# A change to a kernel

A Trainium2 kernel in raw Bass. Each change is traced through the code before it is run; then its result is given, and at the end why.

## The inputs

From the reference program:

~~~python
kernel_name = 'mk_flamingo_gated_d1_seqx_r4_f1fa02'
~~~

The reference program's inputs, by name, type and shape:

~~~text
x: float32 [4, 512, 512]
ctx_2048: float32 [4, 512, 512]
g_xattn: float32 [1]
g_ffn: float32 [1]
L0_xattn_ln_w: float32 [512]
L0_xattn_ln_b: float32 [512]
L0_xattn_wq: float32 [2048, 512]
L0_xattn_wq_scale: float32 []
L0_xattn_q_in_scale: float32 [512]
L0_xattn_wqx: float32 [2048, 512]
L0_xattn_wqx_scale: float32 []
L0_xattn_qx_in_scale: float32 [512]
L0_xattn_wk: float32 [1024, 512]
L0_xattn_wk_scale: float32 []
L0_xattn_k_in_scale: float32 [512]
L0_xattn_wv: float32 [1024, 512]
L0_xattn_wv_scale: float32 []
L0_xattn_v_in_scale: float32 [512]
L0_xattn_w_kv_x: float32 [2048, 512]
L0_xattn_qln_w: float32 [128]
L0_xattn_qln_b: float32 [128]
L0_xattn_kln_w: float32 [128]
L0_xattn_kln_b: float32 [128]
L0_xattn_qxln_w: float32 [128]
L0_xattn_qxln_b: float32 [128]
L0_xattn_kxln_w: float32 [128]
L0_xattn_kxln_b: float32 [128]
L0_xattn_wproj: float32 [512, 4096]
L0_xattn_proj_w_scale: float32 []
L0_xattn_proj_in_scale: float32 []
L0_xattn_proj_smooth: float32 [4096]
L0_ffn_w_gate_up: float32 [4096, 512]
L0_ffn_w_down: float32 [512, 2048]
~~~

## The kernel

This version passes the check below. Parts that the changes do not touch are left out, as marked.

~~~python
from contextlib import ExitStack
import concourse.bass as bass
from concourse import mybir
ALU = mybir.AluOpType
ACT = mybir.ActivationFunctionType
AX = mybir.AxisListType.X
F32 = mybir.dt.float32
F16 = mybir.dt.float16
# ... lines 9 to 15 stand in the diff
NT = NB * 4
NIT = NB * NG
SLOTS = 16
NSLOT = NIT * SLOTS
NHC = NIT * 4
VSCALE = 2.0 ** -11
XSCALE = 2.0 ** -14
PSCALE = 2.0 ** 11
HEAD_VEC = [0, 0, 1, 1, 2, 3]
HEAD_ORDER = [4, 0, 1, 5, 2, 3]
FIRST, PAST = -26, NSLOT + 20
PVLAG = 9
PVS = ((0, 1), (2, 3), (), ())
GEMM_AT = 7
# ... lines 30 to 39 stand in the diff
    "rstd": (10,),
    "norm": (13, 14, 15, 16),
    "turn": (20, 36, 52, 60),
# ... lines 43 to 51 stand in the diff
SPLIT = (23, 29)
COLS = [(0, 256, 0), (256, 512, 1), (512, 640, 2), (640, 768, 3)]
def tiles_at(n):
    it, j = divmod(n - GEMM_AT + 2 * SLOTS, SLOTS)
# ... lines 56 to 59 left out
        it, j = divmod(n - HEADS_AT[o] + SLOTS, SLOTS)
# ... lines 61 to 63 left out
def prep_at(n):
    out = []
    for kt in range(4):
        it, j = divmod(n - PREP_HI[kt] + 2 * SLOTS, SLOTS)
        if j == 0 and 0 < it < NG:
            out.append((it, kt))
    return out
def kv_at(n, what):
    it, j = divmod(n - KV_AT[what] + 2 * SLOTS, SLOTS)
    return [it] if j == 0 and 0 < it < NG else []
def x_steps(n, what):
    b, at = divmod(n, NG * SLOTS)
    if not 0 <= b < NB - 1:
        return []
    return [(b + 1, t) for t, when in enumerate(X_AT[what]) if when == at]
def out_at(n):
    hc, t = divmod(n - PVLAG, 4)
    return [hc] if 0 <= hc < NHC and t == 1 else []
# ... lines 82 to 86 left out
SUMS = [("sum", "wgu", j, j) for j in range(32)] + [("sum", "wd", j, 32 + j) for j in range(16)]
SPLITS = [("split", "wp", j, j) for j in range(32)]
JOBS = [t for i in range(16) for t in SUMS[3 * i:3 * i + 3] + SPLITS[2 * i:2 * i + 2]]
JOBS += [("scale", None, 0, 0)]
JOBS += [("tern", "wgu", j, j) for j in range(32)] + [("tern", "wd", j, 32 + j) for j in range(16)]
K0 = 5 * NG
# ... lines 93 to 104 stand in the diff
    store, summed = {}, {}
    def up(name, m):
        count[name] = count.get(name, 0) + (16 if name.startswith(("l_st", "raw")) else 1)
        value[name, m] = count[name]
    for k in range(K0):
        up(f"raw_ld{k % 2}", k)
    for m, (what, _, _, _) in enumerate(JOBS):
        i = (K0 + m) % 2
        before[m] = (store.get(i), summed.get(i))
        if what != "scale":
# ... lines 115 to 121 left out
        elif what == "split":
# ... lines 123 to 126 left out
JV, JB = job_tables()
def ring_tables():
    order = []
    for n in range(FIRST, PAST):
# ... lines 131 to 136 stand in the diff
BANK, OLDER = ring_tables()
def xy_value(b, kt, v):
# ... lines 139 to 145 left out
    def wait_ge(self, sem, value):
        if value > self.passed.get(sem, 0):
            self.passed[sem] = value
            self.e.wait_ge(self.sems[sem], value)
    def done(self, instruction):
        self.links += 1
        instruction.then_inc(self.sems[self.name], 1)
        self.e.wait_ge(self.sems[self.name], self.links)
SEMS = (
# ... lines 155 to 165 stand in the diff
    ws = nc.dram_tensor("ws", (NG, 128, 8192), F16, kind="Internal").ap()
    catd = nc.dram_tensor("catd", (NB, 128, 32, S), F16, kind="Internal").ap()
    wpld = nc.dram_tensor("wpld", (128, 32, 512), F16, kind="Internal").ap()
    wgt = nc.dram_tensor("wgt", (128, 32, 512), BF16, kind="Internal").ap()
    wdt = nc.dram_tensor("wdt", (128, 16, 512), BF16, kind="Internal").ap()
    with ExitStack() as top:
        psum = top.enter_context(nc.psum_tensor("psum", [128, 8, 512], F32))
        def sbt(stack, name, shape, dt):
# ... lines 174 to 180 stand in the diff
        ratio, rins = c("ratio", [128, 4, 4]), c("rins", [128, 4, 4])
        ysc, ybi = c("ysc", [128, 4, 4]), c("ybi", [128, 4, 4])
# ... lines 183 to 187 left out
        hr2 = c("hr2", [128, 4])
        aco = c("aco", [128, 32])
# ... lines 190 to 195 stand in the diff
        cmx, wmx = c("cmx", [128, 4, 2]), c("wmx", [128, 8, 2])
        cfa, wfa = c("cfa", [128, 4]), c("wfa", [128, 8])
        kfac = [c(f"kfac{i}", [128, 4]) for i in range(4)]
        cpt = c("cpt", [128, 4])
        lsum, flag = c("lsum", [128, 35]), c("flag", [128, 1], mybir.dt.int32)
        raw = [c(f"raw{i}", [128, 1024]) for i in range(2)]
# ... lines 202 to 209 left out
        xh = [a(f"xh{i}", [128, 4, 6, 128]) for i in range(2)]
        ast, bst = [a(f"ast{i}", [128, 2, 6]) for i in range(2)], [a(f"bst{i}", [128, 6]) for i in range(2)]
        ars, brs = [a(f"ars{i}", [128, 2, 4]) for i in range(2)], [a(f"brs{i}", [128, 2, 2]) for i in range(2)]
# ... lines 213 to 219 left out
        psm, prs = a("psm", [128, 8]), a("prs", [128, 8])
# ... lines 221 to 223 left out
        phase_b = ExitStack()
        bb = lambda name, shape, dt=F32: sbt(phase_b, name, shape, dt)
# ... lines 226 to 231 stand in the diff
        sl = [bb(f"sl{i}", [128, 512]) for i in range(2)]
        fo = [bb(f"fo{i}", [128, 512]) for i in range(2)]
        wpl = bb("wpl", [128, 32, 512], F16)
        wds = bb("wds", [128, 16, 512], BF16)
        hh = bb("hh", [128, 2048])
        hq = bb("hq", [128, 2048], BF16)
        hqt = [bb(f"hqt{i}", [128, 16, 128], BF16) for i in range(2)]
# ... lines 239 to 241 left out
        xr2 = [raw[i][:, 0:512] for i in range(2)]
        late_src = {"wgu": wgu, "wd": wd, "wp": wp}
        SB = lambda n: psum[:, n % 4, :]
        OB = psum[:, 4, :]
        PJ = psum[:, 0, :]
        TR = psum[:, 1, :].bitcast(BF16)
# ... lines 248 to 253 stand in the diff
            b, g = divmod(it, NG)
            return it, s, b, s // 2 * 16 + g * 2 + s % 2
# ... lines 256 to 258 left out
        def attention_over(q):
            for name, value in (("pv", NHC), ("o_q", NHC), ("lo", NSLOT), ("hi", NSLOT), ("exp", NSLOT),
                                ("vx_lo", NIT * 4), ("hd_lo", NIT * 6), ("a_n", NIT * 4), ("b_n", NIT * 4),
# ... lines 262 to 272 left out
        def sp_program(handle):
# ... lines 274 to 281 left out
            def load_raw(it, kt):
                k = it * 5 + kt
                q.wait_ge("w_dn", k - 1)
                src = wkv[it] if kt == 4 else w4[it][:, kt * 768:(kt + 1) * 768]
# ... lines 286 to 407 left out
        def pe_program(handle):
            q = Queue(handle, "pe_own", s)
            e = q.e
            def free_bank(use):
                if use in OLDER:
                    kind, i = OLDER[use]
                    if kind == "A":
                        q.wait_ge("a_n", i + 1)
                    elif kind == "B":
                        q.wait_ge("vx_lo", i + 1)
# ... lines 418 to 425 stand in the diff
                    free_bank(("X", 4 * b + kt))
                q.wait_ge("const", 96)
                for t in range(4):
                    q.wait_ge("x_n", 4 * b + t + 1)
                    ins = e.transpose(bank[:, t * 128:(t + 1) * 128], xt[:, t, kt * 128:(kt + 1) * 128], idf[:])
                ins.then_inc(s["x_tr"], 1)
            def gemm(it, tt, part):
# ... lines 433 to 449 left out
                bank = psum[:, BANK["A" if part < 2 else "B", n], :]
                ts = slice(tt * 128, (tt + 1) * 128)
                if part < 3:
                    for v, o0, c0, c1 in ([(0, 0, 0, 256)], [(1, 256, 256, 512)],
                                          [(2, 0, 512, 640), (3, 128, 640, 768)])[part]:
                        for kt in range(4):
                            for h in range(2):
                                ins = e.matmul(bank[:, o0:o0 + c1 - c0], xv[:, v, kt * 512 + tt * 128:kt * 512 + (tt + 1) * 128],
# ... lines 458 to 484 left out
            def pv(hc, t):
# ... lines 486 to 491 left out
                src, v = pt[hc % 2], vx[it % 3] if att else vs[it % 3]
                for k, (u, w) in enumerate(((0, 0), (0, 1), (1, 0))):
                    ins = e.matmul(OB, v[:, t, u, :], src[:, w, t, :], start=t == 0 and k == 0, stop=t == 3 and k == 2)
# ... lines 495 to 497 left out
            def project(T, k0, k1):
                u = T // 2
                rows = cat[u % 2][:, :, T % 2 * 128:(T % 2 + 1) * 128]
                if k0 == 0:
                    q.wait_ge(f"cat_ld{u % 2}", 16 * (u // 2 + 1))
                    q.wait_ge("x1", T)
                    if T == 0:
                        q.wait_ge("l_hi", JV["l_hi", LAST_SPLIT])
                        q.wait_ge("flag", 1)
                        flag_value.append(e.value_load(flag[0:1, 0:1], min_val=0, max_val=1))
# ... lines 508 to 511 left out
                with e.If(flag_value[0] != 0):
                    e.wait_ge(s["wpl_ld"], 16)
                    for kt in range(32):
# ... lines 515 to 520 stand in the diff
                    ins = e.transpose(TR[:, kt * 128:(kt + 1) * 128], h1b[:, kt * 128:(kt + 1) * 128], idb[:])
                ins.then_inc(s["h1_tr"], 1)
            def gate_up(T, k):
                n = T * 4 + k
                pa, pu = AB[n % 2]
                q.wait_ge("h1t", T + 1)
                q.wait_ge("wg_ld", 32)
                q.wait_ge("hh", n - 1)
                for dst, c0 in ((pa, k * 512), (pu, 2048 + k * 512)):
                    for kt in range(4):
                        ins = e.matmul(dst, h1t[T % 2][:, kt, :], wgs[:, kt, c0:c0 + 512], start=kt == 0, stop=kt == 3)
                ins.then_inc(s["gu"], 1)
            def turn_h2(T, half_):
                n = T * 2 + half_
                q.wait_ge("hq", n + 1)
                q.wait_ge("hqt", n)
                for k in range(8):
                    c0 = half_ * 1024 + k * 128
                    ins = e.transpose(TR2[:, k * 128:(k + 1) * 128], hq[:, c0:c0 + 128], idb[:])
                ins.then_inc(s["h2_tr"], 1)
            def down(T):
                q.wait_ge("hqt", T * 2 + 2)
                q.wait_ge("wd_ld", 16)
                q.wait_ge("fin", T)
                for k in range(16):
                    ins = e.matmul(DN, hqt[T % 2][:, k, :], wds[:, k, :], start=k == 0, stop=k == 15)
# ... lines 547 to 552 stand in the diff
                hc, t = divmod(n - PVLAG, 4)
                if 0 <= hc < NHC:
                    for u in PVS[t]:
                        pv(hc, u)
                for it, tt, half in tiles_at(n):
                    gemm(it, tt, 2 * half)
                    gemm(it, tt, 2 * half + 1)
                for it, o in heads_at(n):
# ... lines 561 to 566 stand in the diff
                    project(0, EARLY[k], EARLY[k + 1])
            for T in range(NT + 2):
                if T == 0:
                    project(T, 31, 32)
                elif T < NT:
# ... lines 572 to 584 left out
                if T == 0:
# ... lines 586 to 588 left out
                    q.wait_ge("a_n", NIT * 4)
                    q.wait_ge("b_n", NIT * 4)
# ... lines 591 to 593 left out
                if 0 < T < NT:
                    turn_h1(T)
# ... lines 596 to 603 stand in the diff
            def ctx_part(b, kt):
                q.wait_ge("ctx_ld", 16 * (b + 1))
                q.wait_ge("cxp", b)
                e.tensor_reduce(cpt[:, kt:kt + 1], xt[:, kt, :], AX, ALU.max,
                                apply_absolute_value=True).then_inc(s["cx_pt"], 1)
            def ctx_max(b):
# ... lines 610 to 616 stand in the diff
                                       ALU.mult, ALU.subtract).then_inc(s["cx_lo"], 1)
            def group_factors(it):
                b, g = divmod(it, NG)
                f = kfac[it % 4]
                q.wait_ge("cxf", b + 1)
                q.wait_ge("wxf", g + 1)
                q.wait_ge("b_rs", (it - 3) * 4)
                q.wait_ge("o_y", (it - 3) * 4)
                q.done(e.tensor_scalar(f[:, 0:1], cmx[:, b, 1:2], wmx[:, g, 1:2], 2.0 ** -20, ALU.mult, ALU.mult))
                q.done(e.reciprocal(f[:, 1:2], f[:, 0:1]))
                q.done(e.tensor_scalar(f[:, 1:2], f[:, 1:2], (EPS * D) ** 0.5, None, ALU.mult))
# ... lines 628 to 633 stand in the diff
                for c0, c1, v in COLS:
                    q.wait_ge("w_hi", (it * 4 + kt) * 4 + v + 1)
                    ins = e.scalar_tensor_tensor(wb[i][:, 1, kt, c0:c1], r[:, c0:c1], ratio[:, v, kt:kt + 1],
                                                 wb[i][:, 0, kt, c0:c1], ALU.mult, ALU.subtract)
                ins.then_inc(s["w_dn"], 1)
            def kv_part(it):
                k = it * 5 + 4
                q.wait_ge(f"raw_ld{k % 2}", JV[f"raw_ld{k % 2}", k])
# ... lines 642 to 648 stand in the diff
                e.scalar_tensor_tensor(wkvb[i][:, 1], raw[k % 2][:].rearrange("p (k n) -> p k n", k=4),
                                       wfa[:, it:it + 1], wkvb[i][:, 0], ALU.mult, ALU.subtract).then_inc(s["w_dn"], 1)
# ... lines 651 to 656 left out
            def x_norm(b, t):
                q.wait_ge("x_rs", b + 1)
                e.tensor_scalar(xt[:, t, :], xt[:, t, :], xmv[:, t, 0:1], xr[:, t, 3:4],
                                ALU.subtract, ALU.mult).then_inc(s["x_n"], 1)
# ... lines 661 to 666 left out
            def x_quant(b, k):
                part, step = divmod(k, 5)
                v, half_ = divmod(part, 2)
                src = xq[b % 2][:, v, half_ * 1024:(half_ + 1) * 1024]
# ... lines 671 to 685 left out
            def x_quant_first(v):
                q.wait_ge("xy", xy_value(0, 3, v))
                src = xq[0][:, v, :]
                tmp = pt[0][:, 0].rearrange("p t s -> p (t s)").bitcast(BF16)
                to_e4m3(src, tmp, src.bitcast(F16)).then_inc(s["x_q"], 1)
            def v_lo(it, tt):
                n, ix = it * 4 + tt, it % 3
                bank = psum[:, BANK["B", n], :]
# ... lines 694 to 698 left out
            def stats_a(it, tt):
# ... lines 700 to 702 left out
                bank = psum[:, BANK["A", n], :].rearrange("p (a h i) -> p a i h", a=2, h=2)
                e.bn_stats(ast[n % 2][:, 0, :], bank[:, 0])
                e.bn_stats(ast[n % 2][:, 1, :], bank[:, 1]).then_inc(s["a_st"], 1)
            def stats_b(it, tt):
# ... lines 707 to 709 left out
                bank = psum[:, BANK["B", n], :].rearrange("p (h i) -> p i h", h=2)
                e.bn_stats(bst[n % 2][:], bank[:, 0:128, :]).then_inc(s["b_st"], 1)
# ... lines 712 to 735 stand in the diff
                e.tensor_reduce(nmx[:, n % 8:n % 8 + 1], SB(n), AX, ALU.max, negate=True).then_inc(s["mx"], 1)
            def recip(n):
                k = slice(n % 8, n % 8 + 1)
                q.wait_ge("exp", n + 1)
                e.reciprocal(psm[:, k], psm[:, k]).then_inc(s["rc"], 1)
            def lo(n):
                k = n % 4
                q.wait_ge("hi", n + 1)
                e.scalar_tensor_tensor(pp[k][:, 1, :], SB(n), prs[:, n % 8:n % 8 + 1], pp[k][:, 0, :],
                                       ALU.mult, ALU.subtract).then_inc(s["lo"], 1)
            def out_step(pair, step):
# ... lines 747 to 749 left out
                if step == 0:
                    ins = e.tensor_scalar(y, y, 448.0, -448.0, ALU.min, ALU.max)
                elif step == 1:
                    q.wait_ge("o_q", 2 * pair)
                    ins = e.tensor_scalar(tmp.bitcast(U16), y.bitcast(U16), 0x7F80, None, ALU.bitwise_and)
                elif step == 2:
                    ins = e.tensor_scalar(tmp, tmp, 24.0, 0.375, ALU.mult, ALU.max)
                else:
                    ins = e.tensor_tensor(y, y, tmp, ALU.add)
                ins.then_inc(s["o_w"], 1)
            def job(m):
                what, src, j, _ = JOBS[m]
# ... lines 762 to 776 left out
                else:
                    q.wait_ge("l_hi", JV["l_hi", m])
                    if stored is not None:
                        q.wait_ge(f"l_st{i}", JV[f"l_st{i}", stored])
                        q.wait_ge("l_ab", JV["l_ab", summed])
                    e.tensor_tensor(o.bitcast(F16)[:, 0:512], f, wps[:, j, :], ALU.subtract).then_inc(s["l_lo"], 1)
            def weight_sums():
                q.wait_ge("l_sum", JV["l_sum", LAST_SUM])
                q.done(e.tensor_reduce(wsc[:, 0:1], wsum[:, 0:32], AX, ALU.add))
                e.tensor_reduce(wsc[:, 1:2], wsum[:, 32:48], AX, ALU.add).then_inc(s["l_r"], 1)
# ... lines 787 to 800 stand in the diff
                q.wait_ge(f"x2_ld{T % 2}", 16 * (T // 2 + 1))
                q.wait_ge("fin", T - 2)
                e.scalar_tensor_tensor(xx[:], PJ, cproj[:], xr2[T % 2], ALU.mult, ALU.add).then_inc(s["x1"], 1)
                q.wait_ge("x1", T + 1)
                q.done(e.bn_stats(fst[:], xx[:]))
                e.bn_aggr(fmv[:], fst[:]).then_inc(s["f_mv"], 1)
                q.wait_ge("f_rs", T + 1)
                q.done(e.tensor_scalar(h1[:], xx[:], fmv[:, 0:1], frs[:, 1:2], ALU.subtract, ALU.mult))
                q.done(e.tensor_reduce(m[:, 0:1], h1[:], AX, ALU.max, apply_absolute_value=True))
# ... lines 810 to 815 left out
                e.tensor_scalar(h1b[:], h1[:], MAGIC, 127.0, ALU.subtract, ALU.min).then_inc(s["h1b"], 1)
            def gate(T, k):
                n = T * 4 + k
                m, cols = am[T % 3], slice(k * 512, (k + 1) * 512)
# ... lines 820 to 829 left out
            def quant_h(T):
# ... lines 831 to 837 left out
                for half_ in range(2):
                    part = slice(half_ * 1024, (half_ + 1) * 1024)
                    e.tensor_scalar(hh[:, part], hh[:, part], m[:, 1:2], MAGIC, ALU.mult, ALU.add).then_inc(s["h2m"], 1)
                for half_ in range(2):
                    part = slice(half_ * 1024, (half_ + 1) * 1024)
                    q.wait_ge("h2m", 2 * T + half_ + 1)
                    q.wait_ge("h2_tr", (T - 1) * 2 + half_ + 1)
                    e.tensor_scalar(hq[:, part], hh[:, part], MAGIC, 127.0, ALU.subtract, ALU.min).then_inc(s["hq"], 1)
                e.tensor_scalar(m[:, 3:4], m[:, 2:3], tg[:, 1:2], None, ALU.mult).then_inc(s["m3"], 1)
            def finish(T):
                q.wait_ge("dn", T + 1)
                q.wait_ge("m3", T + 1)
                q.wait_ge(f"o_st{T % 2}", 16 * (T // 2))
                e.scalar_tensor_tensor(fo[T % 2][:], DN, am2[T % 3][:, 3:4], x1[T % 3][:],
                                       ALU.mult, ALU.add).then_inc(s["fin"], 1)
# ... lines 853 to 858 stand in the diff
            e.tensor_tensor(cproj[:], scal_s[:, 4:5], scal_s[:, 5:6], ALU.mult)
            e.tensor_reduce(ha[:], hln_s[:].rearrange("p a (b o) -> p (a b) o", o=1), AX, ALU.max,
                            apply_absolute_value=True).then_inc(s["pre_v"], 1)
# ... lines 862 to 869 stand in the diff
            hmv2 = hm[:].rearrange("p (a b) -> p a b", b=2)
            e.tensor_tensor(cv[:], scal_s[:, 0:4], rcm[:], ALU.mult)
            e.scalar_tensor_tensor(hm2[:], hmv2[:, :, 0], float(D) ** 0.5, hmv2[:, :, 1], ALU.mult, ALU.add)
# ... lines 873 to 882 left out
            for t in range(4):
                x_norm(0, t)
# ... lines 885 to 892 stand in the diff
            q.wait_ge("pre_f", 1)
# ... lines 894 to 912 stand in the diff
            for n in range(FIRST, PAST):
                ph, j = divmod(n, SLOTS)
                if 0 <= n - 1 < NSLOT:
                    recip(n - 1)
                if 0 <= n < NSLOT:
                    row_max(n)
                if 0 <= n - 2 < NSLOT:
                    lo(n - 2)
# ... lines 921 to 931 left out
                for k, step in enumerate(("clip", "field", "step", "add")):
                    for pair in pairs_at(n, OUT_AT[step]):
# ... lines 934 to 941 stand in the diff
                    kv_lo(it)
                if j == FACTORS_AT and 0 < ph + 2 < NIT:
                    group_factors(ph + 2)
                for b, t in x_steps(n, "stats"):
                    x_stats(b, t)
                for b, t in x_steps(n, "norm"):
                    x_norm(b, t)
                for b, k in x_steps(n, "quant"):
                    x_quant(b, k)
                for b, kt in x_steps(n, "bound"):
                    ctx_part(b, kt)
                for b, _ in x_steps(n, "cxp"):
                    ctx_max(b)
                for b, _ in x_steps(n, "cxf"):
# ... lines 956 to 972 stand in the diff
                if T >= 2:
                    finish(T - 2)
# ... lines 975 to 978 left out
        def act_program(handle):
# ... lines 980 to 988 left out
            def v_hi(it, tt):
                n, ix = it * 4 + tt, it % 3
                bank = psum[:, BANK["B", n], :]
# ... lines 992 to 994 left out
                e.activation(vx[ix][:, tt, 0, :], bank[:, 384:512], ACT.Copy, scale=XSCALE).then_inc(s["vh"], 1)
            def head_y(it, o):
# ... lines 997 to 1000 left out
                e.activation(y32[n % 2][:], psum[:, BANK["T", n], :], ACT.Identity, bias=hb[:, vec:vec + 1],
                             scale=hw[:, vec:vec + 1]).then_inc(s["y32"], 1)
            def exps(n):
                k = slice(n % 8, n % 8 + 1)
# ... lines 1005 to 1010 stand in the diff
                e.activation(pp[n % 4][:, 0, :], SB(n), ACT.Copy, scale=prs[:, n % 8:n % 8 + 1]).then_inc(s["hi"], 1)
            def o_out(hc):
                it, k, _, ft = out_place(hc)
                q.wait_ge("pv", hc + 1)
                q.wait_ge(f"cat_st{hc // 2 % 3}", 16 * (hc // 6))
                f = kfac[it % 4][:, k:k + 1] if k >= 2 else aco[:, ft:ft + 1]
                q.wait_ge("gf", it + 1)
                e.activation(cy[hc // 2 % 3][:, hc % 2 * 512:(hc % 2 + 1) * 512], OB, ACT.Copy,
                             scale=f).then_inc(s["o_y"], 1)
            def job(m):
                what, _, j, col = JOBS[m]
                i = (K0 + m) % 2
                f, o = raw[i][:, 0:512], raw[i][:, 512:1024]
                if what == "sum":
                    q.wait_ge(f"raw_ld{i}", JV[f"raw_ld{i}", K0 + m])
                    e.activation(f, f, ACT.Abs, accum_out=wsum[:, col:col + 1]).then_inc(s["l_sum"], 1)
                elif what == "split":
                    q.wait_ge("l_lo", JV["l_lo", m])
                    e.activation(f, o.bitcast(F16)[:, 0:512], ACT.Abs, accum_out=lsum[:, j:j + 1]).then_inc(s["l_ab"], 1)
            q.wait_ge("const", 96)
            e.activation(tg[:], scal_s[:, 6:8], ACT.Tanh).then_inc(s["pre_a"], 1)
            for v in range(4):
                for kt in range(4):
# ... lines 1034 to 1043 stand in the diff
                for it, o in heads_at(n - 1):
                    head_y(it, o)
                for b, kt in x_steps(n - 1, "turn"):
                    x_turned(b, kt, 0)
                    x_turned(b, kt, 1)
# ... lines 1049 to 1056 stand in the diff
            def copy_h1(T):
                q.wait_ge("h1_tr", T + 1)
                q.wait_ge("gu", (T - 2) * 4 + 4)
                e.activation(h1t[T % 2][:].rearrange("p k t -> p (k t)"), TR[:, 0:512], ACT.Copy).then_inc(s["h1t"], 1)
            def silu(T, k):
                n = T * 4 + k
                q.wait_ge("gu", n + 1)
                q.wait_ge("hh", n - 1)
                e.activation(sl[n % 2][:], AB[n % 2][0], ACT.Silu, scale=am[T % 3][:, 2:3]).then_inc(s["sl"], 1)
            def copy_h2(T, half_):
                n = T * 2 + half_
                q.wait_ge("h2_tr", n + 1)
# ... lines 1069 to 1082 left out
                if 0 < T < NT:
                    copy_h1(T)
# ... lines 1085 to 1093 stand in the diff
                e.tensor_scalar(ctxh[:, 0, kt, :], xt[:, kt, :], cfa[:, b:b + 1], 1.0,
                                ALU.mult, ALU.mult).then_inc(s["cx_hi"], 1)
            def prep_w(it, kt):
                k, i = it * 5 + kt, it % 2
                r = raw[k % 2]
                q.wait_ge(f"raw_ld{k % 2}", JV[f"raw_ld{k % 2}", k])
# ... lines 1100 to 1105 stand in the diff
            def kv_hi(it):
                k, i = it * 5 + 4, it % 2
# ... lines 1108 to 1113 stand in the diff
                v, m = xmv[:, :, 1], mhalf[:, 0:4]
                r = [xr[:, :, k] for k in range(4)]
                q.wait_ge("x_mv", 4 * b + 4)
                q.wait_ge("pre_h", 1)
                q.wait_ge("x_n", 4 * b)
                q.done(e.tensor_scalar(r[0], v, 1.0, EPS, ALU.mult, ALU.add))
# ... lines 1120 to 1150 left out
            def head_lo(it, o):
                j, n = HEAD_ORDER[o], it * 6 + o
# ... lines 1153 to 1164 stand in the diff
                q.wait_ge("o_w", hc // 2 * 4 + 4)
                e.tensor_tensor(y.bitcast(F16), y, tmp, ALU.subtract).then_inc(s["o_q"], 1)
            def job(m):
                what, _, j, _ = JOBS[m]
                i = (K0 + m) % 2
                if what == "split":
                    q.wait_ge(f"raw_ld{i}", JV[f"raw_ld{i}", K0 + m])
                    e.tensor_scalar(wps[:, j, :], raw[i][:, 0:512], 1.0, 1.0, ALU.mult, ALU.mult).then_inc(s["l_hi"], 1)
            q.wait_ge("pre_v", 1)
            q.done(e.partition_all_reduce(rcm[:], cm[:], 128, RMAX))
            e.partition_all_reduce(hm[:], ha[:], 128, RMAX).then_inc(s["pre_p"], 1)
            x_rstd(0)
            q.wait_ge("pre_r", 1)
# ... lines 1178 to 1191 stand in the diff
                    else:
                        rstd_b(it, tt)
# ... lines 1194 to 1196 left out
                for k in range(2):
                    for pair in pairs_at(n, OUT_AT["sub"][k]):
# ... lines 1199 to 1222 stand in the diff
                q.done(e.tensor_scalar(frs[:, 0:1], fmv[:, 1:2], 1.0, EPS, ALU.mult, ALU.add))
                e.tensor_tensor(frs[:, 1:2], frs[:, 0:1], mhalf[:, 0:1], ALU.pow).then_inc(s["f_rs"], 1)
# ... lines 1225 to 1272 left out
~~~

## The check

Each version is built for the chip and then run in the instruction-level simulator with its race detector on. The run must end, and the outputs must be finite and agree with the reference within bounds. A version can fail by a data race, a semaphore race, a deadlock, NaN or inf, wrong values, a read of memory that it has not written, or a refusal by the build. The simulator fills memory that was never written with NaN and refuses most reads of bytes that still belong to an earlier tile.

## Change 1, to the kernel above

~~~diff
--- before.py
+++ after.py
@@ -9,7 +9,6 @@
 BF16 = mybir.dt.bfloat16
 U16 = mybir.dt.uint16
 RMAX = bass.bass_isa.ReduceOp.max
-RADD = bass.bass_isa.ReduceOp.add
 EPS = 1e-5
 MAGIC = 12582912.0
 NB, S, DM, D, NG = 4, 512, 512, 128, 8
@@ -30,10 +29,12 @@
 TILES = ((0, 0), (0, 1), (1, 0), (1, 1), (2, 0), (2, 1), (3, 0), (3, 1))
 HEADS_AT = (9, 12, 14, 16, 18, 22)
 FACTORS_AT = 7
-PREP_HI = (-8, -5, -2, 1)
-KV_AT = {"part": 3, "whole": 4, "fac": 6, "hi": 6, "lo": 7}
+PREP_HI = (-10, -6, -4, -1)
+KV_AT = {"part": 2, "spread": 3, "whole": 4, "fac": 5, "hi": 5, "lo": 6}
 OUT_AT = {"clip": 17, "field": 18, "step": 19, "add": 20, "sub": (21, 23), "store": 26}
-JOBS_FROM = 92
+JOBS_FROM, TERN_FROM = 92, 309
+SCALE_AT = {"sum": 303, "whole": 308, "fac": 310}
+FLAG_AT = {"sum": 306, "whole": 324, "fac": 326}
 X_AT = {
     "load": (1,),
     "stats": (4, 6, 8, 10),
@@ -43,9 +44,10 @@
     "ctx": (62,),
     "quant": tuple(range(62, 102)),
     "bound": (70, 72, 74, 76),
-    "cxp": (78,),
-    "cxw": (79,),
-    "cxf": (82,),
+    "cxp": (82,),
+    "cxs": (83,),
+    "cxw": (84,),
+    "cxf": (86,),
     "parts": (102, 102, 103, 103),
 }
 EARLY = (0, 8, 16, 24, 31)
@@ -93,12 +95,12 @@
 LAST_SPLIT = max(m for m, job in enumerate(JOBS) if job[0] == "split")
 LAST_SUM = max(m for m, job in enumerate(JOBS) if job[0] == "sum")
 def job_slots():
-    at = {JOBS_FROM + m * 8 // 3: m for m in range(len(JOBS))}
+    scale = JOBS.index(("scale", None, 0, 0))
+    at = {JOBS_FROM + m * 8 // 3: m for m in range(scale)}
+    at.update({TERN_FROM + (m - scale) * 8 // 3: m for m in range(scale, len(JOBS))})
     at[JOBS_FROM - 4] = -1
     return at
 JOB_AT = job_slots()
-SCALE_AT = [n for n, m in JOB_AT.items() if m >= 0 and JOBS[m][0] == "scale"][0]
-FLAG_AT = [n for n, m in JOB_AT.items() if m == LAST_SPLIT][0] + 4
 def job_tables():
     value, before = {}, {}
     count = {}
@@ -131,6 +133,8 @@
         order += [("AB"[half], it * 4 + tt) for it, tt, half in tiles_at(n)]
         order += [("T", it * 6 + o) for it, o in heads_at(n)]
         order += [("X", 4 * b + kt) for b, kt in x_steps(n, "turn")]
+        order += [("W", it) for it in kv_at(n, "whole")] + [("C", b) for b, _ in x_steps(n, "cxw")]
+        order += [("S", 0)] * (n == SCALE_AT["whole"]) + [("F", 0)] * (n == FLAG_AT["whole"])
     bank = {use: 5 + i % 3 for i, use in enumerate(order)}
     older = {use: order[i - 3] for i, use in enumerate(order) if i >= 3}
     return bank, older
@@ -155,11 +159,11 @@
     "const x_ld ctx_ld w_ld0 w_ld1 raw_ld0 raw_ld1 w_st0 w_st1 cat_st0 cat_st1 cat_st2 l_st0 l_st1 "
     "wg_ld wd_ld wpl_ld cat_ld0 cat_ld1 x2_ld0 x2_ld1 o_st0 o_st1 "
     "pre_v pre_p pre_a pre_h pre_r pre_f pre_w const_ready x_mv x_rs x_n x_tr xy x_w x_q "
-    "cx_pt cxp cxw cxf cx_hi cx_lo wxp wxw wxf wx_hi w_hi w_dn gf "
+    "cx_pt cxp cxs cxw cxf cx_hi cx_lo wxp wxs wxw wxf wx_hi wm wc w_hi w_dn gf "
     "ga gb vh vx_lo a_st b_st a_rs b_rs a_n b_n hd_tr y32 hd_hi hd_lo "
     "scores mx exp rc sc hi lo tr0 tr1 tr2 tr3 pv o_y o_w o_q "
     "l_sum l_r l_ar l_sc l_t2 l_hi l_lo l_ab l_fr l_fa flag "
-    "pj x1 f_mv f_rs h1b h1_tr h1t gu sl hh hx h2m hq m3 h2_tr hqt dn fin "
+    "id_b pj x1 f_mv f_rs h1b h1_tr h1t gu sl hh hx h2m hq m3 h2_tr hqt dn fin "
     "pe_own dve_own act_own pool_own sp_own"
 ).split()
 def flamingo(nc, x, ctx, w4, wkv, lnp, insc, hln, smooth, scal, wp, wgu, wd, ident, out):
@@ -174,7 +178,7 @@
             return stack.enter_context(nc.sbuf_tensor(name, shape, dt))
         c = lambda name, shape, dt=F32: sbt(top, name, shape, dt)
         idf = c("idf", [128, 128])
-        idb = c("idb", [128, 128], BF16)
+        ones, spread = c("ones", [128, 128]), c("spread", [128, 2, 128])
         lnp_s, insc_s, hln_s = c("lnp_s", [128, 8]), c("insc_s", [128, 4, 4]), c("hln_s", [128, 4, 2])
         smo_s, scal_s = c("smo_s", [128, 32]), c("scal_s", [128, 8])
         cm, rcm = c("cm", [128, 4]), c("rcm", [128, 4])
@@ -190,6 +194,7 @@
         tg, cproj = c("tg", [128, 2]), c("cproj", [128, 1])
         wsum = c("wsum", [128, 48])
         wsc = c("wsc", [128, 8])
+        wmean = c("wmean", [128, 2, 5])
         wbt = c("wbt", [128, 2, 8192], F16)
         xqt = c("xqt", [128, 2, 4, 2048], BF16)
         wps = c("wps", [128, 32, 512], F16)
@@ -226,6 +231,7 @@
         x1 = [bb(f"x1_{i}", [128, 512]) for i in range(3)]
         h1 = bb("h1", [128, 512])
         h1b = bb("h1b", [128, 512], BF16)
+        idb = bb("idb", [128, 128], BF16)
         h1t = [bb(f"h1t{i}", [128, 4, 128], BF16) for i in range(2)]
         fst, fmv, frs = bb("fst", [128, 6]), bb("fmv", [128, 2]), bb("frs", [128, 8])
         am, am2 = [bb(f"am{i}", [128, 4]) for i in range(3)], [bb(f"am2_{i}", [128, 8]) for i in range(3)]
@@ -248,6 +254,8 @@
         DN = psum[:, 2, :]
         AB = [(psum[:, 3, :], psum[:, 4, :]), (psum[:, 5, :], psum[:, 6, :])]
         TR2 = psum[:, 7, :].bitcast(BF16)
+        WBANK = lambda it: psum[:, BANK["W", it] if it else 4, 0:128]
+        CBANK = lambda b: psum[:, BANK["C", b] if b else 4, 128:256]
         XBANK = lambda b, kt: psum[:, BANK["X", 4 * b + kt], :] if b > 0 else psum[:, kt, :]
         def out_place(hc):
             it, s = divmod(hc, 4)
@@ -418,8 +426,35 @@
                         q.wait_ge("b_n", i + 1)
                     elif kind == "T":
                         q.wait_ge("y32", i + 1)
+                    elif kind == "X":
+                        q.wait_ge("xy", 4 * i + 4)
+                    elif kind == "W":
+                        q.wait_ge("wxf", i + 1)
+                    elif kind == "C":
+                        q.wait_ge("cxf", i + 1)
                     else:
-                        q.wait_ge("xy", 4 * i + 4)
+                        q.wait_ge("l_sc" if kind == "S" else "flag", 1)
+            def w_whole(it):
+                if it:
+                    free_bank(("W", it))
+                q.wait_ge("wxs", it + 1)
+                e.matmul(WBANK(it), ones[:], spread[:, 0, :], start=True, stop=True).then_inc(s["wxw"], 1)
+            def c_whole(b):
+                if b:
+                    free_bank(("C", b))
+                else:
+                    q.wait_ge("wxf", 1)
+                q.wait_ge("cxs", b + 1)
+                e.matmul(CBANK(b), ones[:], spread[:, 1, :], start=True, stop=True).then_inc(s["cxw"], 1)
+            def scale_whole():
+                free_bank(("S", 0))
+                q.wait_ge("l_r", 1)
+                e.matmul(psum[:, BANK["S", 0], 0:2], ones[:], wsc[:, 0:2], start=True, stop=True).then_inc(s["l_ar"], 1)
+            def flag_whole():
+                free_bank(("F", 0))
+                q.wait_ge("l_fr", 1)
+                e.matmul(psum[:, BANK["F", 0], 0:1], ones[:], lsum[:, 32:33], start=True,
+                         stop=True).then_inc(s["l_fa"], 1)
             def x_turn(b, kt):
                 bank = XBANK(b, kt)
                 if b > 0:
@@ -515,6 +550,7 @@
                         e.matmul(PJ, rows[:, kt, :], wpl[:, kt, :], start=False, stop=False)
                 e.matmul(PJ, rows[:, 31, :], wps[:, 31, :], start=False, stop=True).then_inc(s["pj"], 1)
             def turn_h1(T):
+                q.wait_ge("id_b", 1)
                 q.wait_ge("h1b", T + 1)
                 q.wait_ge("h1t", T)
                 for kt in range(4):
@@ -547,6 +583,8 @@
                 ins.then_inc(s["dn"], 1)
             for kt in range(4):
                 x_turn(0, kt)
+            w_whole(0)
+            c_whole(0)
             for n in range(FIRST, PAST):
                 if 0 <= n < NSLOT:
                     scores(n)
@@ -561,6 +599,14 @@
                     head(it, o)
                 for b, kt in x_steps(n, "turn"):
                     x_turn(b, kt)
+                for it in kv_at(n, "whole"):
+                    w_whole(it)
+                for b, _ in x_steps(n, "cxw"):
+                    c_whole(b)
+                if n == SCALE_AT["whole"]:
+                    scale_whole()
+                if n == FLAG_AT["whole"]:
+                    flag_whole()
                 k = n - NSLOT - 2
                 if 0 <= k < len(EARLY) - 1:
                     q.wait_ge("lo", NSLOT)
@@ -596,8 +642,9 @@
         def dve_program(handle):
             q = Queue(handle, "dve_own", s)
             e = q.e
-            def factor(whole, fac, kind, n):
+            def factor(bank, whole, fac, kind, n):
                 q.wait_ge(kind + "w", n + 1)
+                q.done(e.tensor_reduce(whole, bank, AX, ALU.max))
                 q.done(e.tensor_scalar(whole, whole, 1e-30, None, ALU.max))
                 q.done(e.reciprocal(fac, whole))
                 e.tensor_scalar(fac, fac, 1024.0, None, ALU.mult).then_inc(s[kind + "f"], 1)
@@ -610,7 +657,7 @@
                 q.wait_ge("cx_pt", 4 * b + 4)
                 e.tensor_reduce(cmx[:, b, 0:1], cpt[:], AX, ALU.max, apply_absolute_value=True).then_inc(s["cxp"], 1)
             def ctx_factor(b):
-                factor(cmx[:, b, 1:2], cfa[:, b:b + 1], "cx", b)
+                factor(CBANK(b), cmx[:, b, 1:2], cfa[:, b:b + 1], "cx", b)
             def ctx_lo(b, kt):
                 q.wait_ge("cx_hi", 4 * b + kt + 1)
                 e.scalar_tensor_tensor(ctxh[:, 1, kt, :], xt[:, kt, :], cfa[:, b:b + 1], ctxh[:, 0, kt, :],
@@ -628,6 +675,15 @@
                 e.tensor_tensor(eps6[it % 4][:, 5:6], f[:, 1:2], f[:, 1:2], ALU.mult)
                 e.tensor_scalar(f[:, 2:4], aco[:, 16 + 2 * g:18 + 2 * g], f[:, 0:1], 8.0,
                                 ALU.mult, ALU.mult).then_inc(s["gf"], 1)
+            def head_means(it, kt):
+                k = it * 5 + kt
+                r, h = raw[k % 2], 4 if kt == 4 else 5
+                src = r[:].rearrange("p (k n) -> p k n", k=4)[:, :, 0:128] if kt == 4 else \
+                    r[:, 0:640].rearrange("p (k n) -> p k n", k=5)
+                q.wait_ge(f"raw_ld{k % 2}", JV[f"raw_ld{k % 2}", k])
+                q.wait_ge("wc", k - 1)
+                q.done(e.tensor_reduce(wmean[:, k % 2, 0:h], src, AX, ALU.add))
+                e.tensor_scalar(wmean[:, k % 2, 0:h], wmean[:, k % 2, 0:h], 1.0 / D, None, ALU.mult).then_inc(s["wm"], 1)
             def prep_w(it, kt):
                 k, i = it * 5 + kt, it % 2
                 r = raw[k % 2]
@@ -642,7 +698,7 @@
                 e.tensor_reduce(wmx[:, it, 0:1], raw[k % 2][:], AX, ALU.max,
                                 apply_absolute_value=True).then_inc(s["wxp"], 1)
             def kv_factor(it):
-                factor(wmx[:, it, 1:2], wfa[:, it:it + 1], "wx", it)
+                factor(WBANK(it), wmx[:, it, 1:2], wfa[:, it:it + 1], "wx", it)
             def kv_lo(it):
                 k, i = it * 5 + 4, it % 2
                 q.wait_ge("wx_hi", it + 1)
@@ -712,24 +768,19 @@
             def norm_a(it, tt):
                 n = it * 4 + tt
                 q.wait_ge("a_rs", n + 1)
-                q.wait_ge("a_st", n + 1)
                 q.wait_ge("hd_tr", (it - 1) * 6)
-                for j in range(4):
-                    mean = ast[n % 2][:, j // 2, j % 2 * 3 + 1:j % 2 * 3 + 2]
-                    ins = e.tensor_scalar(xh[it % 2][:, tt, j, :], psum[:, BANK["A", n], j * 128:(j + 1) * 128],
-                                          mean, ars[n % 2][:, 1, j:j + 1], ALU.subtract, ALU.mult)
-                ins.then_inc(s["a_n"], 1)
+                e.tensor_tensor(xh[it % 2][:, tt, 0:4, :], psum[:, BANK["A", n], :].rearrange("p (h i) -> p h i", h=4),
+                                ars[n % 2][:, 1, :].unsqueeze(2).broadcast_to([128, 4, 128]),
+                                ALU.mult).then_inc(s["a_n"], 1)
             def norm_b(it, tt):
                 n = it * 4 + tt
                 q.wait_ge("vh", n + 1)
                 q.wait_ge("b_rs", n + 1)
-                q.wait_ge("b_st", n + 1)
                 q.wait_ge("hd_tr", (it - 1) * 6)
-                for j in range(2):
-                    ins = e.tensor_scalar(xh[it % 2][:, tt, 4 + j, :], psum[:, BANK["B", n], j * 256:j * 256 + 128],
-                                          bst[n % 2][:, j * 3 + 1:j * 3 + 2], brs[n % 2][:, 1, j:j + 1],
-                                          ALU.subtract, ALU.mult)
-                ins.then_inc(s["b_n"], 1)
+                e.tensor_tensor(xh[it % 2][:, tt, 4:6, :],
+                                psum[:, BANK["B", n], :].rearrange("p (h i) -> p h i", h=2)[:, :, 0:128],
+                                brs[n % 2][:, 1, :].unsqueeze(2).broadcast_to([128, 2, 128]),
+                                ALU.mult).then_inc(s["b_n"], 1)
             def row_max(n):
                 q.wait_ge("scores", n + 1)
                 q.wait_ge("exp", n - 7)
@@ -787,14 +838,14 @@
             def weight_scales():
                 q.wait_ge("l_ar", 1)
                 for k, size in ((4, 4096 * 512), (5, 2048 * 512)):
-                    q.done(e.tensor_scalar(wsc[:, k:k + 1], wsc[:, k - 2:k - 1], 1.0 / size, EPS, ALU.mult, ALU.max))
+                    q.done(e.tensor_scalar(wsc[:, k:k + 1], psum[:, BANK["S", 0], k - 4:k - 3], 1.0 / size, EPS, ALU.mult, ALU.max))
                 e.reciprocal(wsc[:, 6:8], wsc[:, 4:6]).then_inc(s["l_sc"], 1)
             def low_sum():
                 q.wait_ge("l_ab", JV["l_ab", LAST_SPLIT])
                 e.tensor_reduce(lsum[:, 32:33], lsum[:, 0:32], AX, ALU.add).then_inc(s["l_fr"], 1)
             def low_flag():
                 q.wait_ge("l_fa", 1)
-                e.tensor_scalar(flag[:], lsum[:, 33:34], 0.0, None, ALU.not_equal).then_inc(s["flag"], 1)
+                e.tensor_scalar(flag[:], psum[:, BANK["F", 0], 0:1], 0.0, None, ALU.not_equal).then_inc(s["flag"], 1)
             def residual(T):
                 xx, m = x1[T % 3], am[T % 3]
                 q.wait_ge("pj", T + 1)
@@ -853,6 +904,7 @@
             q.wait_ge("const", 96)
             e.memset(mhalf[:], -0.5)
             e.memset(root[:], 0.5)
+            e.memset(ones[:], 1.0)
             e.tensor_reduce(cm[:], insc_s[:], AX, ALU.max, apply_absolute_value=True)
             e.reciprocal(rins[:], insc_s[:])
             e.reciprocal(aco[:], smo_s[:])
@@ -862,8 +914,8 @@
             q.wait_ge("pre_v", 1)
             for v in range(4):
                 e.tensor_tensor(ysc[:, v, :], rins[:, v, :], lnp_s[:, 0:4], ALU.mult)
-                e.tensor_tensor(ybi[:, v, :], rins[:, v, :], lnp_s[:, 4:8], ALU.mult)
-            e.tensor_copy(idb[:], idf[:]).then_inc(s["pre_h"], 1)
+                ins = e.tensor_tensor(ybi[:, v, :], rins[:, v, :], lnp_s[:, 4:8], ALU.mult)
+            ins.then_inc(s["pre_h"], 1)
             for t in range(4):
                 x_stats(0, t)
             q.wait_ge("pre_p", 1)
@@ -885,8 +937,9 @@
             q.wait_ge("const_ready", 1)
             e.tensor_tensor(hr2[:, 0:2], hf[:, 0:2], hm2[:, 2:4], ALU.mult)
             e.tensor_tensor(hr2[:, 2:4], hf[:, 2:4], hm2[:, 0:2], ALU.mult).then_inc(s["pre_r"], 1)
-            prep_w(0, 0)
-            prep_w(0, 1)
+            for kt in range(4):
+                head_means(0, kt)
+                prep_w(0, kt)
             for col, v in ((0, 0), (1, 0), (2, 1), (3, 1), (4, 2)):
                 for i in range(4):
                     e.tensor_scalar(eps6[i][:, col:col + 1], cv2[:, v:v + 1], EPS * D, None, ALU.mult)
@@ -894,19 +947,18 @@
             q.done(e.tensor_scalar(hf[:], hf[:], float(D) ** -0.25, None, ALU.mult))
             e.scalar_tensor_tensor(hw[:], hln_s[:, :, 0], float(D) ** 0.5, hf[:], ALU.mult, ALU.mult)
             e.tensor_tensor(hb[:], hln_s[:, :, 1], hf[:], ALU.mult).then_inc(s["pre_w"], 1)
-            x_quant_first(0)
-            prep_w(0, 2)
-            prep_w(0, 3)
-            x_quant_first(1)
-            x_quant_first(2)
             kv_part(0)
-            kv_factor(0)
-            kv_lo(0)
-            x_quant_first(3)
+            head_means(0, 4)
             for kt in range(4):
                 ctx_part(0, kt)
             ctx_max(0)
+            x_quant_first(0)
+            x_quant_first(1)
+            kv_factor(0)
             ctx_factor(0)
+            x_quant_first(2)
+            kv_lo(0)
+            x_quant_first(3)
             for kt in range(4):
                 ctx_lo(0, kt)
             group_factors(0)
@@ -934,8 +986,11 @@
                         out_step(pair, k)
                 for it, kt in prep_at(n - 1):
                     prep_w(it, kt)
+                for it, kt in prep_at(n + 1):
+                    head_means(it, kt)
                 for it in kv_at(n, "part"):
                     kv_part(it)
+                    head_means(it, 4)
                 for it in kv_at(n, "fac"):
                     kv_factor(it)
                 for it in kv_at(n, "lo"):
@@ -956,17 +1011,18 @@
                     ctx_factor(b)
                 for b, kt in x_steps(n - 1, "parts"):
                     ctx_lo(b, kt)
-                if n == SCALE_AT:
+                if n == SCALE_AT["sum"]:
                     weight_sums()
-                if n == SCALE_AT + 3:
+                if n == SCALE_AT["fac"]:
                     weight_scales()
-                if n == FLAG_AT:
+                if n == FLAG_AT["sum"]:
                     low_sum()
-                if n == FLAG_AT + 3:
+                if n == FLAG_AT["fac"]:
                     low_flag()
                 if JOB_AT.get(n - 1, -1) >= 0:
                     job(JOB_AT[n - 1])
             weights_over(q)
+            e.tensor_copy(idb[:], idf[:]).then_inc(s["id_b"], 1)
             for T in range(NT + 2):
                 if T < NT:
                     residual(T)
@@ -1005,6 +1061,11 @@
                 q.wait_ge("mx", n + 1)
                 q.wait_ge("sc", n - 7)
                 e.activation(SB(n), SB(n), ACT.Exp, bias=nmx[:, k], accum_out=psm[:, k]).then_inc(s["exp"], 1)
+            def scale(n):
+                k = slice(n % 8, n % 8 + 1)
+                q.wait_ge("rc", n + 1)
+                q.wait_ge("lo", n - 7)
+                e.activation(prs[:, k], psm[:, k], ACT.Copy, scale=PSCALE).then_inc(s["sc"], 1)
             def hi(n):
                 q.wait_ge("sc", n + 1)
                 q.wait_ge(f"tr{n % 4}", 16 * (n // 4))
@@ -1034,10 +1095,14 @@
                     x_turned(0, kt, v)
             q.wait_ge("pre_w", 1)
             for n in range(FIRST, PAST):
+                if 0 <= n - 1 < NSLOT:
+                    scale(n - 1)
                 if 0 <= n < NSLOT:
                     exps(n)
                 if 0 <= n - 1 < NSLOT:
                     hi(n - 1)
+                for hc in out_at(n):
+                    o_out(hc)
                 for it, tt, half in tiles_at(n - 1):
                     if half == 1:
                         v_hi(it, tt)
@@ -1049,8 +1114,6 @@
                 for b, kt in x_steps(n - 2, "turn"):
                     x_turned(b, kt, 2)
                     x_turned(b, kt, 3)
-                for hc in out_at(n - 1):
-                    o_out(hc)
                 if JOB_AT.get(n - 2, -1) >= 0:
                     job(JOB_AT[n - 2])
             weights_over(q)
@@ -1085,9 +1148,23 @@
         def pool_program(handle):
             q = Queue(handle, "pool_own", s)
             e = q.e
-            def whole_max(part, whole, kind, n):
-                q.wait_ge(kind + "p", n + 1)
-                e.partition_all_reduce(whole, part, 128, RMAX).then_inc(s[kind + "w"], 1)
+            def w_spread(it):
+                q.wait_ge("wxp", it + 1)
+                q.wait_ge("wxw", it)
+                e.tensor_scalar(spread[:, 0, :], idf[:], wmx[:, it, 0:1], 1.0, ALU.mult, ALU.mult).then_inc(s["wxs"], 1)
+            def c_spread(b):
+                q.wait_ge("cxp", b + 1)
+                q.wait_ge("cxw", b)
+                e.tensor_scalar(spread[:, 1, :], idf[:], cmx[:, b, 0:1], 1.0, ALU.mult, ALU.mult).then_inc(s["cxs"], 1)
+            def center(it, kt):
+                k = it * 5 + kt
+                r, h = raw[k % 2], 4 if kt == 4 else 5
+                cols = r[:].rearrange("p (k n) -> p k n", k=4)[:, :, 0:128] if kt == 4 else \
+                    r[:, 0:640].rearrange("p (k n) -> p k n", k=5)
+                q.wait_ge("wm", k + 1)
+                e.tensor_tensor(cols, cols, wmean[:, k % 2, 0:h].unsqueeze(2).broadcast_to([128, h, 128]),
+                                ALU.subtract).then_inc(s["wc"], 1)
+                q.wait_ge("wc", k + 1)
             def ctx_hi(b, kt):
                 q.wait_ge("cxf", b + 1)
                 q.wait_ge("gb", b * NG * 4)
@@ -1100,6 +1177,7 @@
                 q.wait_ge("gb", (it - 1) * 4)
                 q.wait_ge(f"w_st{i}", 16 * (it // 2))
                 q.wait_ge("const_ready", 1)
+                center(it, kt)
                 for c0, c1, v in COLS:
                     e.tensor_scalar(wb[i][:, 0, kt, c0:c1], r[:, c0:c1], ratio[:, v, kt:kt + 1], 1.0,
                                     ALU.mult, ALU.mult).then_inc(s["w_hi"], 1)
@@ -1108,6 +1186,7 @@
                 q.wait_ge("wxf", it + 1)
                 q.wait_ge("gb", (it - 1) * 4)
                 q.wait_ge(f"w_st{i}", 16 * (it // 2))
+                center(it, 4)
                 e.tensor_scalar(wkvb[i][:, 0], raw[k % 2][:].rearrange("p (k n) -> p k n", k=4), wfa[:, it:it + 1], 1.0,
                                 ALU.mult, ALU.mult).then_inc(s["wx_hi"], 1)
             def x_rstd(b):
@@ -1153,12 +1232,6 @@
                 q.wait_ge("hd_hi", n + 1)
                 e.tensor_tensor(qk[it % 2][:, j, 1, :], y32[n % 2][:], qk[it % 2][:, j, 0, :],
                                 ALU.subtract).then_inc(s["hd_lo"], 1)
-            def scale(n):
-                k = slice(n % 8, n % 8 + 1)
-                q.wait_ge("rc", n + 1)
-                q.wait_ge("hi", n - 7)
-                q.wait_ge("lo", n - 7)
-                e.tensor_scalar(prs[:, k], psm[:, k], PSCALE, 1.0, ALU.mult, ALU.mult).then_inc(s["sc"], 1)
             def out_sub(hc):
                 half_ = slice(hc % 2 * 512, (hc % 2 + 1) * 512)
                 y, tmp = cy[hc // 2 % 3][:, half_], cc[:, half_]
@@ -1178,14 +1251,12 @@
             e.tensor_tensor(hf[:], hr2[:], root[:], ALU.pow).then_inc(s["pre_f"], 1)
             for kt in range(4):
                 prep_w(0, kt)
-            whole_max(wmx[:, 0, 0:1], wmx[:, 0, 1:2], "wx", 0)
+            w_spread(0)
+            c_spread(0)
             kv_hi(0)
-            whole_max(cmx[:, 0, 0:1], cmx[:, 0, 1:2], "cx", 0)
             for kt in range(4):
                 ctx_hi(0, kt)
             for n in range(FIRST, PAST):
-                if 0 <= n - 1 < NSLOT:
-                    scale(n - 1)
                 for it, tt, half in tiles_at(n - 1):
                     if half == 0:
                         rstd_a(it, tt)
@@ -1199,24 +1270,18 @@
                         out_sub(2 * pair + k)
                 for it, kt in prep_at(n):
                     prep_w(it, kt)
-                for it in kv_at(n, "whole"):
-                    whole_max(wmx[:, it, 0:1], wmx[:, it, 1:2], "wx", it)
+                for it in kv_at(n, "spread"):
+                    w_spread(it)
                 for it in kv_at(n, "hi"):
                     kv_hi(it)
                 for b, _ in x_steps(n, "rstd"):
                     x_rstd(b)
-                for b, _ in x_steps(n, "cxw"):
-                    whole_max(cmx[:, b, 0:1], cmx[:, b, 1:2], "cx", b)
+                for b, _ in x_steps(n, "cxs"):
+                    c_spread(b)
                 for b, kt in x_steps(n, "parts"):
                     ctx_hi(b, kt)
                 if JOB_AT.get(n, -1) >= 0:
                     job(JOB_AT[n])
-                if n == SCALE_AT + 1:
-                    q.wait_ge("l_r", 1)
-                    e.partition_all_reduce(wsc[:, 2:4], wsc[:, 0:2], 128, RADD).then_inc(s["l_ar"], 1)
-                if n == FLAG_AT + 1:
-                    q.wait_ge("l_fr", 1)
-                    e.partition_all_reduce(lsum[:, 33:34], lsum[:, 32:33], 128, RADD).then_inc(s["l_fa"], 1)
             weights_over(q)
             for T in range(NT):
                 q.wait_ge("f_mv", T + 1)
~~~

### Trace

1. Hunks in order.
- RADD is dropped.
- `PREP_HI`, `KV_AT`, the job slots, `SCALE_AT`, `FLAG_AT` and `X_AT` are retimed.
- `ring_tables` gains uses W, C, S, F in banks 5 to 7.
- Semaphores `cxs`, `wxs`, `wm`, `wc`, `id_b` are added.
- SBUF gains `ones`, `spread`, `wmean`; `idb` moves to phase B.
- `WBANK` and `CBANK` are defined, with bank 4 for index 0.
- PE gains four ones-matmuls. They replace the Pool all-reduces.
- DVE `factor` reads PSUM, and `head_means` is new.
- `norm_a` and `norm_b` drop the mean subtraction.
- Scales and flag read PSUM, and the DVE preamble is reordered.
- `scale` moves from Pool to ACT, and `o_out` moves one slot earlier.
- Pool gains `w_spread`, `c_spread` and `center`.

2. Does centering the weights replace the mean subtraction? For a head, all 128 columns share one v in `COLS`, so the output mean over the head equals the product with the row mean of the weights. `head_means` takes 5 groups of 128 from columns 0:640 for kt 0 to 3. For kt 4 it takes the first 128 of each 256. The B bank holds a head at 0:128 and the context head at 256:384, which are exactly the groups that `norm_b` reads. The algebra holds.

3. The `wmean` slot is k % 2. `head_means` for k waits `q.wait_ge("wc", k - 1)`, which means centers 0 to k-2 have finished, so slot reuse is safe. The reduce is followed by `q.done`, and the scaling increments `wm`. `center` waits `q.wait_ge("wm", k + 1)`, then increments `wc` and waits for it before the high part is written. The consecutive Pool instructions are therefore ordered.

4. Trip it = 0 in the preamble. DVE runs `head_means(0, kt)` and `prep_w(0, kt)` for kt 0 to 3, so `wm` reaches 4. Pool, after `pre_f`, runs `prep_w(0, kt)` with waits wm >= 1, 2, 3, 4, each met before DVE waits on `w_hi`. Raw load k waits w_dn >= k-1, so load 2 needs 1 and load 3 needs 2, both supplied in turn. Then `kv_part(0)` and `head_means(0, 4)` bring `wm` to 5.

5. The first maxima. Pool `w_spread(0)` waits wxp >= 1 and writes `spread[:, 0]`. PE `w_whole(0)` waits wxs >= 1 and writes bank 4, columns 0:128. DVE `kv_factor(0)` waits wxw >= 1 and reads it. PE `c_whole(0)` waits wxf >= 1 before writing the same bank, so PE does not write bank 4 while DVE reads it. The PSUM page counts any TensorE write beside a VectorE read in one bank and quadrant as a collision; this wait separates the two. A diagonal matrix under a matrix of ones puts every partition's maximum on every partition, and `tensor_reduce` with max then gives the whole maximum.

6. The preamble now runs `ctx_part(0, kt)` before `kv_lo(0)`. Could SP hold the context load behind a raw load that needs `w_dn` of 5? The SP program's order is left out, so this stays open. It is not needed for the verdict if something else decides.

7. Now the loop's first trips. `prep_at(n)` gives (it, kt) when n - PREP_HI[kt] + 32 = 16 * it. With the new value -10 and it = 1, kt = 0, n = 16 - 32 - 10 = -26. The other it = 1 slots are -22, -20 and -17. `FIRST` is still -26, so Pool, which calls `for it, kt in prep_at(n)`, runs `prep_w(1, 0)` at its first trip.

8. When does DVE call the matching `head_means(1, 0)`? The added line is `for it, kt in prep_at(n + 1): head_means(it, kt)`. It needs n + 1 = -26, hence n = -27. The DVE loop is `for n in range(FIRST, PAST)` and begins at -26. At n = -26 it evaluates prep_at(-25): for kt 0, divmod(17, 16) = (1, 1); for kt 1, 13; for kt 2, 11; for kt 3, 8. None has j = 0 with it = 1, so nothing is called.

9. Is `head_means(1, 0)` called elsewhere, in the preamble perhaps? The preamble hunk covers old lines 894 to 912, ends with `group_factors(0)`, and the loop follows directly. Its calls are `head_means(0, kt)` and `head_means(0, 4)` only. The function is new, so unchanged hidden lines cannot call it. The call for k = 5 does not exist.

10. Follow the count. After the preamble `wm` is 5. Pool `prep_w(1, 0)` has k = 5 and reaches `center`, which waits wm >= 6. The next increment could come only from `head_means(1, 1)`, at DVE trip n = -23. Before that, DVE trip n = -25 evaluates prep_at(-26) through `for it, kt in prep_at(n - 1): prep_w(it, kt)` and calls `prep_w(1, 0)`. That waits w_hi >= (4 + 0) * 4 + 0 + 1 = 17. Pool's it = 0 preparations gave 16, and the seventeenth comes after the `center` that is blocked. DVE waits on Pool and Pool waits on DVE.

11. Could another increment free either side? `wm` is incremented only in `head_means`, on DVE, and `w_hi` only in Pool's `prep_w`. Both engines' streams are in order, so neither skips ahead. A middle trip would be sound: it = 2, kt = 0 has Pool at -10 and DVE `head_means` at -11, inside the range. The last, it = 7, lies at 70 and 69. Only the first is missed, and it is enough.

12. Remaining places, briefly. `scale` on ACT waits rc >= n+1 and lo >= n-7. The dropped `hi` wait concerns ACT's own reads of `prs`, and `lo` n-8 itself waited on `hi` n-8. `turn_h1` waits `id_b`, which follows the `idb` copy. `ones` is written on DVE before `wxp`, from which `wxs` follows. SBUF growth in the top stack is about 1.3 KiB per partition; the total cannot be formed from the printed lines.

13. Weighing. The missing `head_means(1, 0)` is certain on every schedule and is met at the start of the main loop. The SP order of step 6 could only produce an earlier stall of the same kind. No race or illegal operand was found before it. The forecast is a hang, with Pool held at wm >= 6 and DVE at w_hi >= 17.

Verdict before the run: it deadlocks (chance of passing: 3 in 100).

### Result

The version deadlocked.

~~~text
DeadlockException: Deadlock detected!
simulate(): machine quiescent with 64 timeline(s) still parked — deadlock:
  core 0 I-16610: parked on SemWait { wait: SyncWait { sync_type: semaphore, id: 152, ant_name: Some("s_w_hi"), wait_mode: sem_ge_imm, wait_value: Some(17), wait_reg: None }, receive_overhead_ns: 7 }
  core 0 I-24529: parked on SemWait { wait: SyncWait { sync_type: semaphore, id: 160, ant_name: Some("s_b_st"), wait_mode: sem_ge_imm, wait_value: Some(1), wait_reg: None }, receive_overhead_ns: 8 }
[cut]
~~~

## Trying a fix

Steps 8 to 10 found this. The message's `s_w_hi` 17 is DVE's wait in `prep_w(1, 0)`; its `s_b_st` 1, likely downstream, awaits `stats_b` on the same stalled DVE. The message is cut before Pool's `wm` wait. `FIRST` must precede -26.

~~~diff
--- before.py
+++ after.py
@@ -23,5 +23,5 @@
 HEAD_VEC = [0, 0, 1, 1, 2, 3]
 HEAD_ORDER = [4, 0, 1, 5, 2, 3]
-FIRST, PAST = -26, NSLOT + 20
+FIRST, PAST = -28, NSLOT + 20
 PVLAG = 9
 PVS = ((0, 1), (2, 3), (), ())
~~~

With `FIRST` at -28, DVE calls `head_means(1, 0)` at trip -27, so `wm` reaches 6 and `w_hi` can reach 17. The two trips between `FIRST` and the first preparation, as with the old -8, return; left-out SP lines that look ahead keep that margin. The printed schedules add nothing else at -28 or -27. Bank-ring order and SP order could still hide a fault, but preamble completion is encouraging. Chance of passing: 77 in 100.

The patched version passed the check.

The pass confirms that the earlier start cures the fault; it adds no wait and gives up nothing of the change. The patched version was not run on a chip. "`FIRST` must precede -26" is too strong: a preamble call `head_means(1, 0)` after `group_factors(0)` would also issue the increment, so the start need not move at all. Nor is -28 the least move, as -27 already admits the call. Neither was run. The margin for SP was a guess at left-out lines, which the run does not test alone.

## Why change 1 failed

The deciding rule comes from the code: a counted wait needs its increment to be issued, so a look-ahead call needs a loop that starts early enough for it, or a call before the loop in its place. Before the change the first `prep_w` of the loop lay at -24, inside the range, and DVE only looked back, with `prep_at(n - 1)`. A chip would hang too, since the Trainium skill's page "Debugging Trainium Hangs" names unsatisfiable semaphore waits as a cause of hangs.

The trace in hindsight. The forecast was right, and steps 7 to 10 decided it; they hold. Step 6 left a doubt about the left-out SP program. The first result settles it: DVE reached the wait for 17, which lies past the whole preamble, so the context load did not stall there. Step 12 left the space total open; the version was built and simulated, which settles that. Step 1 is too broad where it says that the matmuls replace the Pool all-reduces: the two in Pool's preamble, into `rcm` and `hm`, stay; the verdict does not turn on it. The trace did not predict the `s_b_st` wait, whose line is not printed. The patched version passed, so no second fault stood behind the first under this check.

To carry over. When a software-pipelined loop gains a producer call at an index shifted ahead of its consumer, or its slot table moves earlier, compute the producer's first trip and check that it is not below the loop's start; otherwise start the loop earlier or let the preamble issue that call.
